# A change to a kernel

A Trainium2 kernel in raw Bass. Each change is traced through the code before it is run; then its result is given, and at the end why.

## The inputs

From the reference program:

~~~python
kernel_name = 'mk_gnn_ffn_d1_gnn_r8_70e40d'
~~~

The reference program's inputs, by name, type and shape:

~~~text
x: float32 [6250, 256]
src: int32 [206250]
dst: int32 [206250]
edge_type_8: int32 [206250]
L0_gnn_weight: float32 [8, 256, 256]
L0_gnn_h_bias: float32 [256]
L0_gnn_loop_weight: float32 [256, 256]
L0_ffn_attention_mask: float32 [8, 1, 1, 512]
L0_ffn_wr: float32 [256, 1]
L0_ffn_br: float32 [1]
L0_ffn_w1: float32 [256, 1024]
L0_ffn_b1: float32 [1024]
L0_ffn_w2: float32 [1024, 256]
L0_ffn_b2: float32 [256]
~~~

## The kernel

This version passes the check below. Parts that the changes do not touch are left out, as marked.

~~~python
import math
import concourse.bass as bass
from concourse import mybir
from contextlib import ExitStack
P = 128
F32 = mybir.dt.float32
BF16 = mybir.dt.bfloat16
I32 = mybir.dt.int32
ALU = mybir.AluOpType
ACT = mybir.ActivationFunctionType
AX = mybir.AxisListType
def gnn_ffn_program(nc, x, src, dst, edge_type, rel_w, h_bias, loop_w, wr, br, w1, b1, w2, b2, out):
    N, D = x.shape
    E = src.shape[0]
    R = rel_w.shape[0]
# ... lines 16 to 18 left out
    NB = -(-N // P)
    LAST = N - (NB - 1) * P
# ... lines 21 to 23 left out
    J = 3
    EP = 128
    GE = J * EP
    WHOLE_PAIR = J * P
    PAIRS_FULL = E // WHOLE_PAIR
    SLOTS = 8
    RING = 16
    STAGES = 2
    TURNS = (2, 3)
    LAG = 2
    AHEAD = 7
    NG_FULL = E // GE
    NG = -(-E // GE)
    NGT = -(-NG // 8) * 8
    LOAD = 8
    CONSTS = 7
    GT = 5
    ROW = GT * P
    W = P // R
    KR = KC * R
    OPEN = P + W
    WAIT_CLEAR = 3
    LOOP, LOOP_TAKE, CLOSE, CLEAR, RELATION, ENTER, DEVIATE, NORM = -1, 0, 1, 2, 2, 4, 5, 6
    TURN, TURN_TAKE, UP, GELU, DOWN, LEAVE = 7, 8, 9, 10, 12, 13
    TICKS = NG + LAG + LEAVE
    def closing_group(b):
        share = (b + 1) * P / N
        if share >= 1:
            return NG - 1
# ... lines 53 to 58 stand in the diff
    SELECTED = max(1, int(0.5 * N)) - 1
    SCALE = 0.7071067811865476
    EPS = 1e-5
    FFN_STEPS = 7
    BANK = 512
    assert NB == NCH * CH and NCH % 2 == 1 and NGT <= GT * P and W * R == P
    ctx = ExitStack()
    with ctx:
        def sb(name, shape, dt=F32):
            return ctx.enter_context(nc.sbuf_tensor(name, shape, dt))
        def sem(name):
            return ctx.enter_context(nc.semaphore(name))
# ... lines 71 to 74 left out
        acc = sb("acc", [P, NB, D])
# ... lines 76 to 79 left out
        gather_rows = sb("gather_rows", [P, NGT, J], I32)
        keys = sb("keys", [P, NGT, J], BF16)
        sums = sb("sums", [P, KR, 2 * OPEN])
        closed = sb("closed", [P, KR, P])
        onehot = sb("onehot", [P, SLOTS, J, P])
        hidden = sb("hidden", [P, HC, P])
        flat = acc[:, :, :].rearrange("p b d -> p (b d)")
        def edge_area(k):
# ... lines 88 to 99 stand in the diff
        chunk_rows = [ring_rows[:, c * CH:(c + 1) * CH, :] for c in range(NCH - 1)] + [closed_rows[:, 0:CH, :]]
        loop_sb = sb("loop_sb", [P, KC, D])
        normed_x = sb("normed_x", [P, D])
        normed_x_t = sb("normed_x_t", [P, KC, P])
        x_block = sb("x_block", [P, D])
        resid = sb("resid", [P, D])
        position = sb("position", [1, NGT], I32)
        stage = sb("stage", [P, STAGES, D])
# ... lines 108 to 114 stand in the diff
        stats = sb("stats", [P, 6])
        moments = sb("moments", [P, 2])
        deviation = sb("deviation", [P, 1])
        rstd = sb("rstd", [P, 1])
        eps = sb("eps", [P, 1])
        zero = sb("zero", [P, 1])
        one = sb("one", [P, 1])
# ... lines 122 to 124 left out
        bias_b = sb("bias_b", [P, D])
        b2_b = sb("b2_b", [P, D])
# ... lines 127 to 131 left out
        one_rows = one[:, 0:1].broadcast_to([P, P])
        def areas(of):
            at = [0]
            def take(n, dt=F32):
                a = of[:, at[0]:at[0] + n]
                at[0] += n
                return a if dt is F32 else a.bitcast(dt)
            return take
        general_rows_sb, general_messages = (closed[:, h * KR // 2:(h + 1) * KR // 2, :].rearrange("p k n -> p (k n)")
                                             for h in range(2))
        early = areas(hidden[:, :, :].rearrange("p m n -> p (m n)"))
        edge_src, edge_type_i, edge_dst = (early(J, I32) for _ in range(3))
        edge_type_f, edge_dst_f, shifted = (early(J) for _ in range(3))
        of_relation = early(R)
        block_first = early(NB)
# ... lines 147 to 153 stand in the diff
        before = rt(P)
        pick_counts, digits, candidates, reached = (rt(15) for _ in range(4))
        above_count, floor_, passed, quota, real, pad_key = (rt(1) for _ in range(6))
        tied, above, key_hi, key_lo, zeros, keep = (rt(NB) for _ in range(6))
        key_i, sign_i, half_i = (rt(NB, I32) for _ in range(3))
        tie_base = rt(NB + 1)
        banks = [ctx.enter_context(nc.psum_tensor(f"bank{i}", [P, BANK], F32)) for i in range(8)]
        columns = banks[7][:, 0:P]
        pads_set = sem("pads_set")
# ... lines 163 to 169 stand in the diff
        rel_in = sem("rel_in")
        small_in = sem("small_in")
        ffn_w_in = sem("ffn_w_in")
        norm_step = sem("norm_step")
        norm_deviation = sem("norm_deviation")
        norm_scaled = sem("norm_scaled")
# ... lines 176 to 178 left out
        acc_ready = sem("acc_ready")
# ... lines 180 to 182 left out
        bounds_set = sem("bounds_set")
# ... lines 184 to 187 left out
        src_f_ready = sem("src_f_ready")
        index_step = sem("index_step")
        keys_flat = sem("keys_flat")
# ... lines 191 to 193 left out
        bad_ready = sem("bad_ready")
        bad_total = sem("bad_total")
        row_step = sem("row_step")
# ... lines 197 to 238 left out
        full_tiles = NG_FULL // P
        rest = NG_FULL - full_tiles * P
        last_first = (NCH - 1) * CH
        last_whole = (N - last_first * P) // CH
        last_rest = N - last_first * P - last_whole * CH
        block = ctx.enter_context(nc.Block())
        @block.sync
        def _(sp):
            sp.wait_ge(pads_set, 1)
            sp.dma_start(src_s[:, 0:full_tiles, :], src[0:full_tiles * P * GE].rearrange("(t p e) -> p t e", p=P, e=GE)).then_inc(src_in, 16)
# ... lines 249 to 254 stand in the diff
                sp.wait_ge(norm_pool_ready, c + 1)
# ... lines 256 to 263 stand in the diff
                         allow_slow_non_contiguous=True).then_inc(small_in, 16)
            for k in range(KC):
                sp.dma_start(rel_sb[:, k, :].rearrange("p (r o) -> p r o", r=R),
                             rel_w[:, k * P:(k + 1) * P, :].rearrange("r p o -> p r o")).then_inc(rel_in, 16)
            sp.dma_start(w1_sb[:, :, :], w1.rearrange("(k p) h -> p k h", p=P)).then_inc(ffn_w_in, 16)
            sp.dma_start(w2_sb[:, :, :], w2.rearrange("(m p) d -> p m d", p=P)).then_inc(ffn_w_in, 16)
# ... lines 270 to 272 left out
            sp.wait_ge(stored, 16 * NCH)
            sp.dma_start(normed_x[:, :], table_blocks[0]).then_inc(normed_x_in, 16)
            sp.dma_start(x_block[:, :], x_blocks[0]).then_inc(x_block_in, 16)
            def keep_residual(b):
                sp.wait_ge(resid_ready, b + 1)
                sp.dma_start(residual_blocks[b], resid[:, :]).then_inc(resid_stored, 16)
            for b in range(1, NB):
                sp.wait_ge(loop_turned, b)
                sp.dma_start(normed_x[:, :], table_blocks[b]).then_inc(normed_x_in, 16)
                sp.wait_ge(agg_taken, b + 1)
                if b < NB - 1:
                    sp.dma_start(x_block[:, :], x_blocks[b]).then_inc(x_block_in, 16)
                else:
                    sp.dma_start(x_block[0:LAST, :], x[(NB - 1) * P:N, :]).then_inc(x_block_in, 16)
                keep_residual(b - 1)
            keep_residual(NB - 1)
            sp.wait_ge(summed, NG)
            sp.wait_ge(agg_ready, NB + 1)
            sp.wait_ge(resid_stored, 16 * NB)
            for c in range(NCH):
                sp.dma_start(chunk_rows[c], residual_chunks[c]).then_inc(resid_in[c], 16)
            for q in range(NB // 4):
                sp.wait_ge(output_ready, 4 * q + 4)
                sp.dma_start(out[4 * q * P:4 * (q + 1) * P, :].rearrange("(b p) d -> p b d", p=P),
                             acc[:, 4 * q:4 * q + 4, :]).then_inc(written, 16)
            sp.wait_ge(output_ready, NB)
            sp.dma_start(out[(NB - 1) * P:N, :], acc[0:LAST, NB - 1, :]).then_inc(written, 16)
            sp.wait_ge(written, 16 * (NB // 4 + 1))
        @block.gpsimd
        def _(pool):
            nc.gpsimd.memset(src_s[:, GT - 1, :], 0).then_inc(pads_set, 1)
# ... lines 304 to 307 left out
                pool.dma_start(chunk_rows[c], x_chunks[c]).then_inc(x_in[c], 16)
            pool.wait_ge(node_pad_set, 1)
            pool.dma_start(closed_rows[0:last_whole, 0:CH, :],
                           x[last_first * P:last_first * P + last_whole * CH, :].rearrange("(p v) d -> p v d", v=CH)).then_inc(x_last_in, 16)
            pool.dma_start(closed_rows[last_whole:last_whole + 1, 0:last_rest, :],
                           x[N - last_rest:N, :].rearrange("(p v) d -> p v d", p=1)).then_inc(x_last_in, 16)
# ... lines 314 to 324 stand in the diff
            nc.gpsimd.memset(one[:, :], 1.0).then_inc(consts, 1)
            nc.gpsimd.iota(iota0[:, :], [[1, P]], base=0, channel_multiplier=0,
                           allow_small_or_imprecise_dtypes=True).then_inc(consts, 1)
            nc.gpsimd.iota(part[:, :], [[0, 1]], base=0, channel_multiplier=1,
                           allow_small_or_imprecise_dtypes=True).then_inc(consts, 1)
            nc.gpsimd.iota(block_first[:, :], [[P, NB]], base=0, channel_multiplier=0,
                           allow_small_or_imprecise_dtypes=True).then_inc(consts, 1)
# ... lines 332 to 337 stand in the diff
                pool.wait_ge(norm_scaled, 2 * c + 2)
                pool.sem_inc(pool_carrier, 1)
                for v in range(ACT_TILES, CH):
# ... lines 341 to 354 stand in the diff
                    pool.wait_ge(summed, g - RING + 1)
                for j in range(J):
                    pool.indirect_dma_start(messages[0:EP, g % RING, j * D:(j + 1) * D], None, table,
                                            bass.IndirectOffsetOnAxis(ap=gather_rows[0:EP, g, j:j + 1], axis=0)).then_inc(gathered[g % RING], 16)
            pool.wait_ge(stored, 16 * NCH)
            pool.wait_ge(slab_taken, GT)
            pool.sem_inc(pool_carrier, 1)
# ... lines 362 to 365 left out
            def general_load(g, whole):
                for to, a in ((edge_src, src), (edge_type_i, edge_type), (edge_dst, dst)):
                    for first, n, parts in (((0, J, P),) if whole else ((0, (E - g * WHOLE_PAIR) // P, P),
                                                                       ((E - g * WHOLE_PAIR) // P, 1, (E - g * WHOLE_PAIR) % P))):
                        if n == 0 or parts == 0:
                            continue
                        piece = a[0:PAIRS_FULL * WHOLE_PAIR].rearrange("(g j p) -> g p j", p=P, j=J)[g] if whole else \
                            a[g * WHOLE_PAIR + first * P:g * WHOLE_PAIR + first * P + n * parts].rearrange("(j p) -> p j", p=parts)
                        pool.dma_start(to[0:parts, first:first + n], piece,
# ... lines 375 to 380 left out
            with pool.If(flag > 0):
                pool.sem_inc(general_added, 1)
                with pool.Fori(0, PAIRS_FULL) as g:
                    pool.wait_ge(general_added, g * NB + 1)
                    pool.sem_inc(pool_carrier, 1)
                    general_load(g, True)
                    pool.wait_ge(general_in, 48 * (g + 1))
                    pool.sem_inc(pool_carrier, 1)
# ... lines 389 to 398 left out
            for g in range(RING, NG):
                gather(g)
        @block.scalar
        def _(act):
            for s in (ffn_norm_t, ffn_gelu, slot_cleared):
                act.sem_inc(s, 1)
# ... lines 405 to 407 left out
            def norm_chunk(c):
                act.wait_ge(norm_scaled, 2 * c + 2)
                act.sem_inc(wait_carrier, 1)
                for v in range(ACT_TILES):
                    last = nc.scalar.activation(chunk_rows[c][:, v, :], chunk_rows[c][:, v, :], ACT.Identity,
                                                bias=chunk_shift[:, c, v:v + 1], scale=chunk_rstd[:, c, v:v + 1])
                last.then_inc(norm_ready, 1)
            def take_tables(kind):
                for n in range(kind * GT, (kind + 1) * GT):
                    k, t = n // GT, n % GT
                    to = (gather_rows, keys)[k]
                    width = min(P, NGT - t * P)
                    act.wait_ge(slab_turned, n + 1)
                    nc.scalar.activation(to[0:EP, t * P:t * P + width, :].rearrange("p g j -> p j g"),
                                         banks[n % 2][0:EP, 0:J * P].rearrange("p (j g) -> p j g", j=J)[:, :, 0:width],
                                         ACT.Copy).then_inc(slab_taken, 1)
            act.wait_ge(consts, CONSTS)
            deviate_chunk(0)
            for c in range(NCH):
                if c + 1 < NCH:
                    deviate_chunk(c + 1)
# ... lines 429 to 434 stand in the diff
                nc.scalar.activation(stage[:, g % STAGES, :], banks[g % STAGES][:, 0:D], ACT.Copy).then_inc(staged, 1)
            def close(b):
                act.wait_ge(carried, b + 1)
                act.wait_ge(agg_ready, b + 1)
                nc.scalar.activation(closed[:, :, :], sums[:, :, (b & 1) * OPEN:(b & 1) * OPEN + P], ACT.Copy).then_inc(closed_ready, 1)
            def clear(b):
                act.wait_ge(closed_ready, b + 1)
                nc.scalar.activation(sums[:, :, (b & 1) * OPEN:(b & 1) * OPEN + OPEN],
                                     zero[:, 0:1].unsqueeze(1).broadcast_to([P, KR, OPEN]), ACT.Copy).then_inc(slot_cleared, 1)
            def loop_take(b):
                act.wait_ge(loop_turned, b + 1)
                act.wait_ge(agg_ready, b + 1)
                nc.scalar.activation(normed_x_t[:, :, :].rearrange("p k n -> p (k n)"), banks[4][:, 0:D],
                                     ACT.Copy).then_inc(loop_t_ready, 1)
# ... lines 449 to 451 left out
            def ffn_turn_take(b):
                act.wait_ge(ffn_turned, b + 2)
                act.wait_ge(ffn_up, b + 1)
                nc.scalar.activation(normed_t[:, :, :].rearrange("p k n -> p (k n)"), banks[4][:, 0:D],
                                     ACT.Copy).then_inc(ffn_norm_t, 1)
            def ffn_activate(b, half):
                if half == 0:
                    act.wait_ge(ffn_up, b + 2)
                    act.wait_ge(ffn_down, b + 1)
                for m in range(half * HC // 2, (half + 1) * HC // 2):
                    last = nc.scalar.activation(hidden[:, m, :], banks[5 + m // 4][:, m % 4 * P:(m % 4 + 1) * P],
# ... lines 463 to 471 stand in the diff
                if g - CLOSE in closing:
                    close(closing[g - CLOSE])
                if g - CLEAR in closing:
                    clear(closing[g - CLEAR])
                if g - DEVIATE in closing:
# ... lines 477 to 485 left out
        def _(pe):
            for s in (ffn_turned, ffn_up, ffn_down, agg_ready):
                pe.sem_inc(s, 1)
            pe.wait_ge(consts, CONSTS)
            def turn_tables(k):
                slab = (src_f, key_s)[k]
                pe.wait_ge((src_f_ready, keys_flat)[k], 1)
                for t in range(GT):
                    n = k * GT + t
                    if n > 1:
                        pe.wait_ge(slab_taken, n - 1)
                    for j in range(J):
# ... lines 498 to 509 stand in the diff
            pe.wait_ge(tables_ready, 1)
            def general_pair(g):
                for j in range(J):
                    n = J * g + j
                    pe.wait_ge(general_rows, 16 * J * (g + 1))
                    pe.wait_ge(general_message, n + 1)
                    for k in range(KC):
                        last = nc.tensor.transpose(banks[5][:, k * P:(k + 1) * P],
                                                   general_rows_sb[:, j * D + k * P:j * D + (k + 1) * P], ident[:, :])
                    last.then_inc(general_turned, 1)
                    pe.wait_ge(general_t, n + 1)
                    for q in range(4):
                        for k in range(KC):
                            last = nc.tensor.matmul(banks[q][:, :], normed_t[:, k, :], rel_sb[:, k, q * BANK:(q + 1) * BANK],
                                                    start=(k == 0), stop=(k == KC - 1))
                    last.then_inc(general_products, 1)
                pe.wait_ge(general_message, J * g + J + 1)
                pe.sem_inc(wait_carrier, 1)
                with pe.Fori(0, NB) as b:
                    n = g * NB + b
                    pe.wait_ge(general_onehot, n + 1)
                    for j in range(J):
                        last = nc.tensor.matmul(banks[4][:, 0:D], onehot[:, SLOTS - 1, j, :], general_messages[:, j * D:(j + 1) * D],
                                                start=(j == 0), stop=(j == J - 1))
                    last.then_inc(general_summed, 1)
# ... lines 535 to 539 left out
            def sum_group(g):
# ... lines 541 to 544 left out
                for j in range(J):
                    last = nc.tensor.matmul(banks[g % STAGES][:, 0:D], onehot[0:EP, g % SLOTS, j, :],
                                            messages[0:EP, slot, j * D:(j + 1) * D], start=(j == 0), stop=(j == J - 1))
                last.then_inc(summed, 1)
            def turn_group(g):
# ... lines 550 to 552 left out
                for k in range(KC):
                    last = nc.tensor.transpose(banks[TURNS[g % 2]][:, k * P:(k + 1) * P],
                                               stage[:, g % STAGES, k * P:(k + 1) * P], ident[:, :])
                last.then_inc(turned, 1)
            def loop_turn(b):
                pe.wait_ge(normed_x_in, 16 * b + 16)
                pe.wait_ge(ffn_norm_t, b + 1)
                for k in range(KC):
                    last = nc.tensor.transpose(banks[4][:, k * P:(k + 1) * P], normed_x[:, k * P:(k + 1) * P], ident[:, :])
                last.then_inc(loop_turned, 1)
            def relation_products(b, k):
# ... lines 564 to 569 left out
                for r in range(R):
                    nc.tensor.matmul(banks[4][:, 0:D], closed[:, k * R + r, :], rel_sb[:, k, r * D:(r + 1) * D],
                                     start=(k == 0 and r == 0), stop=False)
                last = nc.tensor.matmul(banks[4][:, 0:D], normed_x_t[:, k, :], loop_sb[:, k, :],
                                        start=False, stop=(k == KC - 1))
                if k == KC - 1:
                    last.then_inc(agg_ready, 1)
            def ffn_turn(b):
                pe.wait_ge(ffn_norm, b + 1)
                for k in range(KC):
                    last = nc.tensor.transpose(banks[4][:, k * P:(k + 1) * P], normed[:, k * P:(k + 1) * P], ident[:, :])
                last.then_inc(ffn_turned, 1)
            def ffn_first(b, first=0, past=HC):
                if b == 0 and first == 0:
                    pe.wait_ge(ffn_w_in, 32)
                if first == 0:
                    pe.wait_ge(ffn_norm_t, b + 2)
                    pe.wait_ge(ffn_done, 2 * b + 1)
                for m in range(first, past):
                    for k in range(KC):
                        last = nc.tensor.matmul(banks[5 + m // 4][:, m % 4 * P:(m % 4 + 1) * P],
                                                w1_sb[:, k, m * P:(m + 1) * P], normed_t[:, k, :],
                                                start=(k == 0), stop=(k == KC - 1))
                if past == HC:
                    last.then_inc(ffn_up, 1)
            def ffn_second(b, first=0, past=HC):
                if first == 0:
                    pe.wait_ge(ffn_gelu, b + 2)
                for m in range(first, past):
                    last = nc.tensor.matmul(banks[5][:, 0:D], hidden[:, m, :], w2_sb[:, m, :],
                                            start=(m == 0), stop=(m == HC - 1))
                if past == HC:
                    last.then_inc(ffn_down, 1)
            for g in range(TICKS):
                if LAG <= g < NG + LAG:
                    turn_group(g - LAG)
                if g < NG:
# ... lines 607 to 618 left out
            for r in range(8):
# ... lines 620 to 624 left out
                nc.tensor.matmul(banks[0][:, 0:15], one_rows, pick_counts[:, :], start=True, stop=True).then_inc(counts_out, 1)
            pe.wait_ge(counts_in, 9)
            nc.tensor.matmul(banks[0][:, 0:1], one_rows, above_count[:, :], start=True, stop=True)
            nc.tensor.matmul(banks[1][:, 0:NB], one_rows, tied[:, :], start=True, stop=True)
            nc.tensor.matmul(banks[2][:, 0:NB], before[:, :], tied[:, :], start=True, stop=True).then_inc(counts_out, 1)
        @block.vector
        def _(dve):
            V = nc.vector
            count = {}
            for s in (agg_taken, ffn_done):
                dve.sem_inc(s, 1)
            def link(s, ins):
                count[s.name] = count.get(s.name, 0) + 1
                ins.then_inc(s, 1)
                dve.wait_ge(s, count[s.name])
            def moments_of(c):
# ... lines 641 to 643 left out
                dve.sem_inc(wait_carrier, 1)
                for v in range(CH):
                    V.bn_aggr(chunk_moments[:, c, v, :], chunk_stats[:, c, v, :]).then_inc(norm_step, 1)
            def factors_of(c):
                dve.wait_ge(norm_deviation, c + 1)
                V.reciprocal(chunk_rstd[:, c, :], chunk_deviation[:, c, :]).then_inc(norm_scaled, 1)
                dve.wait_ge(norm_scaled, 2 * c + 1)
                V.scalar_tensor_tensor(chunk_shift[:, c, :], chunk_moments[:, c, :, 0], -1.0, chunk_rstd[:, c, :], ALU.mult, ALU.mult).then_inc(norm_scaled, 1)
            def index(ins):
# ... lines 653 to 697 stand in the diff
                else:
                    dve.wait_ge(x_last_in, 32)
                moments_of(c)
            load_moments(0)
            for c in range(NCH):
# ... lines 703 to 711 stand in the diff
            dve.sem_inc(tables_ready, 1)
            def build(q):
                u = 2 * q % SLOTS
                V.tensor_tensor(onehot[0:EP, u:u + 2, :, :].rearrange("p u j c -> p (u j) c"),
                                columns[0:EP, :].unsqueeze(1).broadcast_to([EP, 2 * J, P]),
                                keys[0:EP, 2 * q:2 * q + 2, :].rearrange("p g j -> p (g j)").unsqueeze(2).broadcast_to([EP, 2 * J, P]),
                                ALU.is_equal).then_inc(onehot_ready, 1)
            V.tensor_copy(columns, iota0[:, :]).then_inc(columns_ready, 1)
            dve.wait_ge(columns_ready, 1)
            dve.wait_ge(slab_taken, 2 * GT)
            build(0)
# ... lines 723 to 729 stand in the diff
                    dve.wait_ge(general_rows, 16 * J * (g + 1))
                    V.tensor_copy(edge_type_f[:, :], edge_type_i[:, :]).then_inc(general_cast, 1)
                    V.tensor_copy(edge_dst_f[:, :], edge_dst[:, :]).then_inc(general_cast, 1)
                    dve.wait_ge(general_cast, (2 + J * R) * g + 3)
                    for j in range(J):
                        n = J * g + j
                        V.tensor_scalar(of_relation[:, :], iota0[:, 0:R], edge_type_f[:, j:j + 1], None, ALU.is_equal).then_inc(general_cast, 1)
                        dve.wait_ge(general_turned, n + 1)
                        V.tensor_copy(normed_t[:, :, :].rearrange("p k n -> p (k n)"), banks[5][:, 0:D]).then_inc(general_t, 1)
                        dve.wait_ge(general_products, n + 1)
                        for r in range(R):
                            done = (2 + J * R) * g + 3 + j * R + r + 1
                            dve.wait_ge(general_cast, done)
                            to = general_messages[:, j * D:(j + 1) * D]
                            product = banks[r // 2][:, r % 2 * D:(r % 2 + 1) * D]
                            if r == 0:
                                ins = V.tensor_scalar(to, product, of_relation[:, 0:1], None, ALU.mult)
                            else:
                                ins = V.scalar_tensor_tensor(to, product, of_relation[:, r:r + 1], to, ALU.mult, ALU.add)
                            ins.then_inc(general_message if r == R - 1 else general_cast, 1)
                        dve.wait_ge(general_message, n + 2)
                        dve.sem_inc(wait_carrier, 1)
                    with dve.Fori(0, NB) as b:
                        n = g * NB + b
                        dve.wait_ge(general_added, n + 1)
                        V.tensor_scalar(shifted[:, :], edge_dst_f[:, :], block_first[:, bass.ds(b, 1)], None,
                                        ALU.subtract).then_inc(general_shift, 1)
                        dve.wait_ge(general_shift, n + 1)
                        for j in range(J):
                            last = V.tensor_scalar(onehot[:, SLOTS - 1, j, :], iota0[:, :], shifted[:, j:j + 1], None, ALU.is_equal)
                        last.then_inc(general_onehot, 1)
                        dve.wait_ge(general_summed, n + 1)
                        V.scalar_tensor_tensor(acc[:, b, :], banks[4][:, 0:D], SCALE, acc[:, b, :],
                                               ALU.mult, ALU.add).then_inc(general_added, 1)
# ... lines 764 to 766 left out
            def load_places(g):
                registers = [dve.alloc_register(f"place{g + n}") for n in range(LOAD)]
                dve.load(registers, position[0:1, g:g + LOAD])
                return [dve.snap(register, donate=True, min_val=0, max_val=OPEN + P - 1) for register in registers]
            def add_group(g, places):
                dve.wait_ge(turned, g + 1)
                to = bass.ds(places[g % LOAD], W)
# ... lines 774 to 777 left out
                if g - 1 - WAIT_CLEAR in closed_at:
                    dve.wait_ge(slot_cleared, closed_at[g - 1 - WAIT_CLEAR] + 2)
                V.scalar_tensor_tensor(sums[:, :, to], banks[TURNS[g % 2]][:, 0:D].rearrange("p (n m) -> p n m", m=W),
                                       regular[:, 0:1], sums[:, :, to], ALU.mult, ALU.add).then_inc(sum_taken, 1)
            def carry(b):
                slot = (b & 1) * OPEN
                dve.wait_ge(sum_taken, closes[b] + 1)
                dve.wait_ge(slot_cleared, b + 1)
                V.tensor_tensor(sums[:, :, OPEN - slot:OPEN - slot + W], sums[:, :, slot + P:slot + P + W],
                                sums[:, :, OPEN - slot:OPEN - slot + W], ALU.add).then_inc(carried, 1)
# ... lines 788 to 790 left out
            def ffn_enter(b):
                dve.wait_ge(agg_ready, b + 2)
                dve.wait_ge(x_block_in, 16 * b + 16)
                V.scalar_tensor_tensor(x1[:, :], banks[4][:, 0:D], SCALE, x_block[:, :], ALU.mult, ALU.add).then_inc(agg_taken, 1)
                dve.wait_ge(agg_taken, b + 2)
                step(b, 1, V.tensor_tensor(x1[:, :], x1[:, :], acc[:, b, :], ALU.add))
                step(b, 2, V.bn_stats(stats[:, :], x1[:, :]))
                V.bn_aggr(moments[:, :], stats[:, :]).then_inc(ffn_step, 1)
            def ffn_normalize(b):
# ... lines 800 to 803 left out
                V.tensor_scalar(normed[:, :], x1[:, :], moments[:, 0:1], rstd[:, 0:1],
                                ALU.subtract, ALU.mult).then_inc(ffn_norm, 1)
# ... lines 806 to 808 left out
                V.tensor_tensor(resid[:, :], x1[:, :], normed[:, :], ALU.add).then_inc(resid_ready, 1)
                dve.wait_ge(resid_ready, b + 1)
                dve.sem_inc(ffn_step, 1)
                V.tensor_tensor_reduce(out=x1[:, :], in0=normed[:, :], in1=wr_b[:, :], scale=1.0, scalar=0.0,
                                       op0=ALU.mult, op1=ALU.add, accum_out=w_block[:, 0:1]).then_inc(ffn_step, 1)
                dve.wait_ge(ffn_step, FFN_STEPS * b + 6)
                V.tensor_scalar(w_all[:, b:b + 1], w_block[:, 0:1], br_b[:, 0:1], None, ALU.add).then_inc(ffn_step, 1)
            def ffn_leave(b):
                dve.wait_ge(ffn_step, FFN_STEPS * b + 7)
                dve.wait_ge(ffn_down, b + 2)
                V.tensor_tensor(acc[:, b, :], banks[5][:, 0:D], b2_b[:, :], ALU.add).then_inc(ffn_done, 1)
                dve.wait_ge(ffn_done, 2 * b + 2)
                V.tensor_scalar(acc[:, b, :], acc[:, b, :], w_all[:, b:b + 1],
                                None, ALU.mult).then_inc(ffn_done, 1)
            def routing_constants():
                link(pick_step, V.tensor_scalar(before[:, :], iota0[:, :], part[:, 0:1], None, ALU.is_gt))
                link(pick_step, V.memset(zeros[:, :], 0.0))
                link(pick_step, V.tensor_scalar(real[:, :], part[:, :], float(LAST), None, ALU.is_lt))
                link(pick_step, V.tensor_scalar(pad_key[:, :], real[:, :], 40000.0, -40000.0, ALU.mult, ALU.add))
# ... lines 828 to 838 stand in the diff
                    if n % LOAD == 0:
                        places = load_places(n)
                    add_group(n, places)
                    if n % 2 == 1 and n + AHEAD < NG:
                        build((n + AHEAD) // 2)
                if g in closing:
# ... lines 845 to 852 left out
            w_bits = w_all[:, :].bitcast(I32)
            link(pick_step, V.tensor_scalar(sign_i[:, :], w_bits, 31, 0x7FFFFFFF, ALU.arith_shift_right, ALU.bitwise_and))
# ... lines 855 to 857 left out
            link(pick_step, V.tensor_scalar(half_i[:, :], key_i[:, :], 0xFFFF, None, ALU.bitwise_and))
            link(pick_step, V.tensor_copy(key_lo[:, :], half_i[:, :]))
            link(pick_step, V.tensor_scalar(key_hi[:, NB - 1:NB], key_hi[:, NB - 1:NB], real[:, 0:1], pad_key[:, 0:1], ALU.mult, ALU.add))
            def radix_round(r, keys, shift):
                link(pick_step, V.tensor_scalar(candidates[:, :], digits[:, :], float(1 << shift), floor_[:, 0:1], ALU.mult, ALU.add))
                link(pick_step, V.tensor_tensor(compared[:, :, :], keys.unsqueeze(1).broadcast_to([P, 15, NB]),
                                                candidates[:, :].unsqueeze(2).broadcast_to([P, 15, NB]), ALU.is_ge))
                V.tensor_reduce(pick_counts[:, :], compared[:, :, :], AX.X, ALU.add).then_inc(counts_in, 1)
                dve.wait_ge(counts_out, r + 1)
                link(pick_step, V.tensor_scalar(reached[:, :], banks[0][:, 0:15], float(SELECTED), None, ALU.is_ge))
                link(pick_step, V.tensor_reduce(passed[:, :], reached[:, :], AX.X, ALU.add))
                link(pick_step, V.scalar_tensor_tensor(floor_[:, :], passed[:, :], float(1 << shift), floor_[:, :], ALU.mult, ALU.add))
            for r in range(4):
                radix_round(r, key_hi[:, :], 12 - 4 * r)
            link(pick_step, V.tensor_scalar(above[:, :], key_hi[:, :], floor_[:, 0:1], 65536.0, ALU.is_gt, ALU.mult))
            link(pick_step, V.tensor_scalar(tied[:, :], key_hi[:, :], floor_[:, 0:1], None, ALU.is_equal))
            link(pick_step, V.tensor_scalar(key_lo[:, :], key_lo[:, :], 1.0, None, ALU.add))
            link(pick_step, V.tensor_tensor(key_lo[:, :], key_lo[:, :], tied[:, :], ALU.mult))
            link(pick_step, V.tensor_tensor(key_lo[:, :], key_lo[:, :], above[:, :], ALU.add))
            link(pick_step, V.tensor_scalar(key_lo[:, :], key_lo[:, :], -1.0, None, ALU.add))
# ... lines 878 to 881 left out
            link(pick_step, V.tensor_scalar(above[:, :], key_lo[:, :], floor_[:, 0:1], None, ALU.is_gt))
            link(pick_step, V.tensor_scalar(tied[:, :], key_lo[:, :], floor_[:, 0:1], None, ALU.is_equal))
            V.tensor_reduce(above_count[:, :], above[:, :], AX.X, ALU.add).then_inc(counts_in, 1)
            dve.wait_ge(counts_out, 9)
            link(pick_step, V.tensor_scalar(quota[:, :], banks[0][:, 0:1], -1.0, float(SELECTED), ALU.mult, ALU.add))
            link(pick_step, V.tensor_copy(key_hi[:, :], banks[1][:, 0:NB]))
            link(pick_step, V.tensor_tensor_scan(tie_base[:, 1:NB + 1], key_hi[:, :], zeros[:, :], 0.0, ALU.add, ALU.add))
            link(pick_step, V.tensor_tensor(keep[:, :], banks[2][:, 0:NB], tie_base[:, 0:NB], ALU.add))
            link(pick_step, V.tensor_scalar(keep[:, :], keep[:, :], quota[:, 0:1], None, ALU.is_lt))
            link(pick_step, V.tensor_tensor(keep[:, :], keep[:, :], tied[:, :], ALU.mult))
            link(pick_step, V.tensor_tensor(keep[:, :], keep[:, :], above[:, :], ALU.add))
            dve.wait_ge(ffn_done, 2 * NB + 1)
            for b in range(NB):
# ... lines 895 to 897 left out
                V.scalar_tensor_tensor(acc[:, b, :], acc[:, b, :], keep[:, b:b + 1], chunk_rows[c][:, v, :],
                                       ALU.mult, ALU.add).then_inc(output_ready, 1)
_NAMES = ["x", "src", "dst", "edge_type_8", "L0_gnn_weight", "L0_gnn_h_bias", "L0_gnn_loop_weight",
# ... lines 901 to 917 left out
~~~

## The check

Each version is built for the chip and then run in the instruction-level simulator with its race detector on. The run must end, and the outputs must be finite and agree with the reference within bounds. A version can fail by a data race, a semaphore race, a deadlock, NaN or inf, wrong values, a read of memory that it has not written, or a refusal by the build. The simulator fills memory that was never written with NaN and refuses most reads of bytes that still belong to an earlier tile.

## Change 1, to the kernel above

~~~diff
--- before.py
+++ after.py
@@ -53,6 +53,7 @@
         spread = 5 * math.sqrt(E * share * (1 - share))
         return min(NG - 1, math.ceil((share * E + spread) / GE) - 1)
     closes = [closing_group(b) for b in range(NB)]
+    BOUNDS = 2 * NB + 1 - (closes[NB - 1] + 1 + WAIT_CLEAR >= NG)
     closed_at = {g: b for b, g in enumerate(closes)}
     closing = {g + LAG: b for b, g in enumerate(closes)}
     assert len(closing) == NB and NG % 2 == 0 and all(closes[b] + LEAVE < closes[b + 2] for b in range(NB - 2))
@@ -88,12 +89,6 @@
             return flat[:, k * GT * GE:(k + 1) * GT * GE]
         src_s, type_s, dst_s = (edge_area(k).bitcast(I32).rearrange("p (t e) -> p t e", t=GT) for k in range(3))
         src_f, key_s = (edge_area(k).rearrange("p (t e) -> p t e", t=GT) for k in (3, 4))
-        def row_area(k, dt=F32):
-            a = flat[0:1, k * ROW:(k + 1) * ROW]
-            return a if dt is F32 else a.bitcast(dt)
-        gmin_i, block_i = row_area(0, I32), row_area(1, I32)
-        offset_i, parity_i = row_area(2, I32), row_area(3, I32)
-        block_f, below, beyond = row_area(4), row_area(5), row_area(6)
         lowest_block, highest_block = (flat[0:1, 5 * GT * GE + k * ROW:5 * GT * GE + k * ROW + NG] for k in range(2))
         ring_rows = messages[:, :, :].rearrange("p s (v d) -> p (s v) d", d=D)
         closed_rows = closed[:, :, :].rearrange("p k n -> p (k n)").rearrange("p (v d) -> p v d", d=D)
@@ -108,7 +103,6 @@
         flag_i = sb("flag_i", [1, 1], I32)
         regular = sb("regular", [P, 1])
         bad = sb("bad", [P, 1])
-        violations = sb("violations", [1, 1])
         normed = sb("normed", [P, D])
         normed_t = sb("normed_t", [P, KC, P])
         x1 = sb("x1", [P, D])
@@ -147,7 +141,11 @@
         chunk_stats = early(NB * 6).rearrange("p (c v s) -> p c v s", c=NCH, v=CH)
         chunk_moments = early(NB * 2).rearrange("p (c v s) -> p c v s", c=NCH, v=CH)
         chunk_deviation, chunk_rstd, chunk_shift = (early(NB).rearrange("p (c v) -> p c v", c=NCH) for _ in range(3))
-        gmin, gspan = (early(GT) for _ in range(2))
+        gmin, block_f, offset_f = (early(GT) for _ in range(3))
+        gmin_i, block_i, parity_i, offset_i = (early(GT, I32) for _ in range(4))
+        bounds = early(2 * GT).rearrange("p (k t) -> p k t", k=2)
+        faults = early(3 * GT)
+        gspan, below, beyond = (faults[:, k * GT:(k + 1) * GT] for k in range(3))
         routing = sb("routing", [P, 15 * NB + P + 4 * 15 + 6 + 9 * NB + NB + 1])
         rt = areas(routing)
         compared = rt(15 * NB).rearrange("p (d b) -> p d b", d=15)
@@ -163,7 +161,12 @@
         node_pad_set = sem("node_pad_set")
         consts = sem("consts")
         src_in = sem("src_in")
-        edges_in = sem("edges_in")
+        dst_in = sem("dst_in")
+        type_in = sem("type_in")
+        bias_in = sem("bias_in")
+        bounds_clear = sem("bounds_clear")
+        bounds_turned = sem("bounds_turned")
+        offsets_ready = sem("offsets_ready")
         x_in = [sem(f"x_in{c}") for c in range(NCH - 1)]
         x_last_in = sem("x_last_in")
         loop_in = sem("loop_in")
@@ -249,6 +252,7 @@
             sp.dma_start(src_s[0:rest, full_tiles, :], src[full_tiles * P * GE:NG_FULL * GE].rearrange("(p e) -> p e", e=GE)).then_inc(src_in, 16)
             sp.dma_start(src_s[rest:rest + 1, full_tiles, 0:E - NG_FULL * GE],
                          src[NG_FULL * GE:E].rearrange("(p e) -> p e", p=1)).then_inc(src_in, 16)
+            sp.dma_start(bias_b[:, :], h_bias.rearrange("(o d) -> o d", o=1).broadcast_to([P, D])).then_inc(bias_in, 16)
             sp.dma_start(loop_sb[:, :, :], loop_w.rearrange("(k p) o -> p k o", p=P)).then_inc(loop_in, 16)
             def store(c):
                 sp.wait_ge(norm_ready, c + 1)
@@ -256,8 +260,7 @@
                 sp.dma_start(table_chunks[c], chunk_rows[c]).then_inc(stored, 16)
             for c in range(NCH):
                 store(c)
-            for to, a in ((bias_b, h_bias), (b2_b, b2)):
-                sp.dma_start(to[:, :], a.rearrange("(o d) -> o d", o=1).broadcast_to([P, D])).then_inc(small_in, 16)
+            sp.dma_start(b2_b[:, :], b2.rearrange("(o d) -> o d", o=1).broadcast_to([P, D])).then_inc(small_in, 16)
             sp.dma_start(wr_b[:, :], wr.rearrange("d o -> o d").broadcast_to([P, D])).then_inc(small_in, 16)
             sp.dma_start(br_b[:, :], br.rearrange("(o d) -> o d", o=1).broadcast_to([P, 1])).then_inc(small_in, 16)
             sp.dma_start(b1_col[:, :], b1.rearrange("(m p) -> p m", p=P),
@@ -314,11 +317,11 @@
             nc.gpsimd.memset(dst_s[:, GT - 1, :], -1).then_inc(pads_set, 1)
             nc.gpsimd.memset(type_s[:, GT - 1, :], 0).then_inc(pads_set, 1)
             pool.wait_ge(pads_set, 3)
-            for a, to in ((dst, dst_s), (edge_type, type_s)):
-                pool.dma_start(to[:, 0:full_tiles, :], a[0:full_tiles * P * GE].rearrange("(t p e) -> p t e", p=P, e=GE)).then_inc(edges_in, 16)
-                pool.dma_start(to[0:rest, full_tiles, :], a[full_tiles * P * GE:NG_FULL * GE].rearrange("(p e) -> p e", e=GE)).then_inc(edges_in, 16)
+            for a, to, landed in ((dst, dst_s, dst_in), (edge_type, type_s, type_in)):
+                pool.dma_start(to[0:rest, full_tiles, :], a[full_tiles * P * GE:NG_FULL * GE].rearrange("(p e) -> p e", e=GE)).then_inc(landed, 16)
                 pool.dma_start(to[rest:rest + 1, full_tiles, 0:E - NG_FULL * GE],
-                               a[NG_FULL * GE:E].rearrange("(p e) -> p e", p=1)).then_inc(edges_in, 16)
+                               a[NG_FULL * GE:E].rearrange("(p e) -> p e", p=1)).then_inc(landed, 16)
+                pool.dma_start(to[:, 0:full_tiles, :], a[0:full_tiles * P * GE].rearrange("(t p e) -> p t e", p=P, e=GE)).then_inc(landed, 16)
             nc.gpsimd.memset(ident[:, :], 0.0).then_inc(node_pad_set, 1)
             nc.gpsimd.memset(eps[:, :], EPS).then_inc(consts, 1)
             nc.gpsimd.memset(zero[:, :], 0.0).then_inc(consts, 1)
@@ -332,6 +335,14 @@
             pool.wait_ge(node_pad_set, 2)
             nc.gpsimd.affine_select(out=ident[:, :], in_=ident[:, :], compare_op=ALU.not_equal, fill=1.0,
                                     base=0, pattern=[[-1, P]], channel_multiplier=1).then_inc(consts, 1)
+            def set_bounds(k, of, lag):
+                for b in range(NB + 1):
+                    first = closes[b - 1] + 1 + lag if b else 0
+                    last = min(closes[b] + 1 + lag if b < NB else NG, NG)
+                    if first < last:
+                        nc.gpsimd.memset(of[:, first:last], float(b + k)).then_inc(bounds_set, 1)
+            nc.gpsimd.memset(bounds[:, 0, :], 0.0).then_inc(bounds_clear, 1)
+            nc.gpsimd.memset(bounds[:, 1, :], float(NB)).then_inc(bounds_clear, 1)
             pool.wait_ge(src_in, 16 * 3)
             nc.gpsimd.tensor_copy(src_f, src_s).then_inc(src_f_ready, 1)
             for c in range(NCH):
@@ -341,14 +352,11 @@
                     last = nc.gpsimd.tensor_scalar(chunk_rows[c][:, v, :], chunk_rows[c][:, v, :], chunk_rstd[:, c, v:v + 1],
                                                    chunk_shift[:, c, v:v + 1], ALU.mult, ALU.add)
                 last.then_inc(norm_pool_ready, 1)
+                if c == 1:
+                    set_bounds(0, lowest_block, 0)
+                if c == 3:
+                    set_bounds(1, highest_block, WAIT_CLEAR)
             nc.gpsimd.memset(sums[:, :, :], 0.0).then_inc(sums_clear, 1)
-            pool.wait_ge(src_f_ready, 1)
-            for k, of, lag in ((0, lowest_block, 0), (1, highest_block, WAIT_CLEAR)):
-                for b in range(NB + 1):
-                    first = closes[b - 1] + 1 + lag if b else 0
-                    last = min(closes[b] + 1 + lag if b < NB else NG, NG)
-                    if first < last:
-                        nc.gpsimd.memset(of[:, first:last], float(b + k)).then_inc(bounds_set, 1)
             last_row = pool.to_reg(NB * P - 1)
             def gather(g):
                 if g >= RING:
@@ -429,6 +437,15 @@
                 norm_chunk(c)
                 if c == 1:
                     take_tables(0)
+            def fill_acc(first, past):
+                nc.scalar.activation(acc[:, first:past, :], bias_b[:, :].unsqueeze(1).broadcast_to([P, past - first, D]),
+                                     ACT.Copy).then_inc(acc_ready, 1)
+            act.wait_ge(bias_in, 16)
+            act.wait_ge(src_f_ready, 1)
+            fill_acc(0, GT * GE // D)
+            fill_acc(-(-3 * GT * GE // D), 4 * GT * GE // D)
+            act.wait_ge(bounds_turned, 1)
+            fill_acc(-(-5 * GT * GE // D), NB)
             take_tables(1)
             def stage_group(g):
                 act.wait_ge(summed, g + 1)
@@ -463,9 +480,10 @@
                                                 ACT.Gelu_apprx_tanh, bias=b1_col[:, m:m + 1])
                 if half == 1:
                     last.then_inc(ffn_gelu, 1)
-            act.wait_ge(small_in, 16 * 5)
+            act.wait_ge(small_in, 16 * 4)
             act.wait_ge(tables_ready, 1)
-            nc.scalar.activation(acc[:, :, :], bias_b[:, :].unsqueeze(1).broadcast_to([P, NB, D]), ACT.Copy).then_inc(acc_ready, 1)
+            fill_acc(GT * GE // D, -(-3 * GT * GE // D))
+            fill_acc(4 * GT * GE // D, -(-5 * GT * GE // D))
             for g in range(TICKS):
                 if g < NG:
                     stage_group(g)
@@ -498,12 +516,19 @@
                         last = nc.tensor.transpose(banks[n % 2][0:EP, j * P:(j + 1) * P], slab[:, t, j * EP:(j + 1) * EP], ident[:, :])
                     last.then_inc(slab_turned, 1)
             turn_tables(0)
-            pe.wait_ge(keys_flat, 1)
+            pe.wait_ge(bounds_set, BOUNDS)
+            for k, of in ((0, lowest_block), (1, highest_block)):
+                for t in range(GT):
+                    n = min(P, NG - t * P)
+                    last = nc.tensor.matmul(banks[2][0:n, k * GT + t:k * GT + t + 1], of[:, t * P:t * P + n], one[0:1, 0:1],
+                                            start=True, stop=True)
+            last.then_inc(bounds_turned, 1)
+            turn_tables(1)
+            pe.wait_ge(offsets_ready, 1)
             for t in range(GT):
-                last = nc.tensor.matmul(banks[(4, 7)[t // 4]][0:1, t % 4 * P:(t % 4 + 1) * P], gmin[:, t:t + 1],
+                last = nc.tensor.matmul(banks[(4, 7)[t // 4]][0:1, t % 4 * P:(t % 4 + 1) * P], offset_f[:, t:t + 1],
                                         ident[:, :], start=True, stop=True)
             last.then_inc(spread, 1)
-            turn_tables(1)
             pe.wait_ge(bad_ready, 1)
             pe.wait_ge(slab_taken, 2 * GT)
             nc.tensor.matmul(banks[0][:, 0:1], one_rows, bad[:, :], start=True, stop=True).then_inc(bad_total, 1)
@@ -653,45 +678,45 @@
                 link(index_step, ins)
             def row(ins):
                 link(row_step, ins)
+            def bounds_stage():
+                dve.wait_ge(bounds_clear, 2)
+                dve.wait_ge(bounds_turned, 1)
+                turned_bounds = banks[2][:, 0:2 * GT].rearrange("p (k t) -> p k t", k=2)
+                index(V.tensor_copy(bounds[:, :, 0:GT - 1], turned_bounds[:, :, 0:GT - 1]))
+                index(V.tensor_copy(bounds[0:NG - (GT - 1) * P, :, GT - 1:], turned_bounds[0:NG - (GT - 1) * P, :, GT - 1:]))
             def index_stage():
-                dve.wait_ge(edges_in, 16 * 6)
+                dve.wait_ge(dst_in, 16 * 3)
                 last_tile = key_s[:, GT - 1, :]
                 index(V.tensor_scalar(last_tile, dst_s[:, GT - 1, :], 0.0, 16384.0, ALU.is_lt, ALU.mult))
                 index(V.tensor_tensor(last_tile, last_tile, dst_s[:, GT - 1, :], ALU.add))
                 whole = GT - 1
                 index(V.tensor_reduce(gmin[:, 0:whole], dst_s[:, 0:whole, :], AX.X, ALU.min))
                 index(V.tensor_reduce(gmin[:, whole:], key_s[:, whole:, :], AX.X, ALU.min))
+                index(V.tensor_scalar_min(gmin, gmin, float(N - 1)))
+                index(V.tensor_tensor(key_s, dst_s, gmin.unsqueeze(2).broadcast_to([P, GT, GE]), ALU.subtract))
+                dve.wait_ge(type_in, 16 * 3)
+                V.scalar_tensor_tensor(key_s, type_s, float(W), key_s, ALU.mult, ALU.add).then_inc(keys_flat, 1)
+            def offset_stage():
+                index(V.tensor_copy(gmin_i, gmin))
+                index(V.tensor_scalar(offset_i, gmin_i, P - 1, None, ALU.bitwise_and))
+                index(V.tensor_scalar(block_i, gmin_i, P.bit_length() - 1, None, ALU.logical_shift_right))
+                index(V.tensor_copy(block_f, block_i))
+                index(V.tensor_tensor(below, bounds[:, 0, :], block_f, ALU.is_gt))
+                index(V.tensor_tensor(beyond, block_f, bounds[:, 1, :], ALU.is_gt))
+                index(V.tensor_tensor(block_f, block_f, bounds[:, 0, :], ALU.max))
+                index(V.tensor_tensor(block_f, block_f, bounds[:, 1, :], ALU.min))
+                index(V.tensor_copy(block_i, block_f))
+                index(V.tensor_scalar(parity_i, block_i, 1, None, ALU.bitwise_and))
+                V.scalar_tensor_tensor(offset_f, parity_i, float(OPEN), offset_i, ALU.mult, ALU.add).then_inc(offsets_ready, 1)
+            def fault_stage():
                 index(V.tensor_reduce(gspan, dst_s, AX.X, ALU.max))
-                index(V.tensor_scalar_min(gmin, gmin, float(N - 1)))
                 index(V.tensor_tensor(gspan, gspan, gmin, ALU.subtract))
-                index(V.tensor_tensor(key_s, dst_s, gmin.unsqueeze(2).broadcast_to([P, GT, GE]), ALU.subtract))
-                V.scalar_tensor_tensor(key_s, type_s, float(W), key_s, ALU.mult, ALU.add).then_inc(keys_flat, 1)
                 index(V.tensor_scalar(gspan, gspan, float(W), None, ALU.is_ge))
-                index(V.tensor_reduce(bad[:, :], gspan, AX.X, ALU.add))
-            def window_stage():
-                dve.wait_ge(src_f_ready, 1)
+                V.tensor_reduce(bad[:, :], faults, AX.X, ALU.add).then_inc(bad_ready, 1)
+            def position_stage():
                 dve.wait_ge(spread, 1)
-                V.tensor_copy(gmin_i[:, 0:BANK], banks[4][0:1, :]).then_inc(row_step, 1)
-                V.tensor_copy(gmin_i[:, BANK:ROW], banks[7][0:1, 0:ROW - BANK]).then_inc(row_step, 1)
-                count[row_step.name] = 2
-                dve.wait_ge(row_step, 2)
-                row(V.tensor_scalar(offset_i, gmin_i, P - 1, None, ALU.bitwise_and))
-                row(V.tensor_scalar(block_i, gmin_i, P.bit_length() - 1, None, ALU.logical_shift_right))
-                row(V.tensor_copy(block_f, block_i))
-            def order_stage():
-                dve.wait_ge(bounds_set, 2 * NB + 1 - (closes[NB - 1] + 1 + WAIT_CLEAR >= NG))
-                row(V.tensor_tensor(below[:, 0:NG], lowest_block, block_f[:, 0:NG], ALU.is_gt))
-                row(V.tensor_tensor(beyond[:, 0:NG], block_f[:, 0:NG], highest_block, ALU.is_gt))
-                row(V.tensor_tensor(below[:, 0:NG], below[:, 0:NG], beyond[:, 0:NG], ALU.add))
-                row(V.tensor_reduce(violations[:, :], below[:, 0:NG], AX.X, ALU.add))
-                row(V.tensor_tensor(bad[0:1, :], bad[0:1, :], violations[:, :], ALU.add))
-                dve.sem_inc(bad_ready, 1)
-                row(V.tensor_tensor(block_f[:, 0:NG], block_f[:, 0:NG], lowest_block, ALU.max))
-                row(V.tensor_tensor(block_f[:, 0:NG], block_f[:, 0:NG], highest_block, ALU.min))
-                row(V.tensor_copy(block_i, block_f))
-                row(V.tensor_scalar(parity_i, block_i, 1, None, ALU.bitwise_and))
-                row(V.scalar_tensor_tensor(offset_i, parity_i, float(OPEN), offset_i, ALU.mult, ALU.add))
-                row(V.tensor_copy(position[:, :], offset_i[:, 0:NGT]))
+                row(V.tensor_copy(position[:, 0:BANK], banks[4][0:1, :]))
+                row(V.tensor_copy(position[:, BANK:NGT], banks[7][0:1, 0:NGT - BANK]))
             def load_moments(c):
                 if c < NCH - 1:
                     dve.wait_ge(x_in[c], 16)
@@ -703,9 +728,11 @@
                 if c + 1 < NCH:
                     load_moments(c + 1)
                 factors_of(c)
+            bounds_stage()
             index_stage()
-            window_stage()
-            order_stage()
+            offset_stage()
+            fault_stage()
+            position_stage()
             dve.wait_ge(bad_total, 1)
             row(V.tensor_scalar(regular[:, :], banks[0][:, 0:1], 0.0, None, ALU.is_equal))
             row(V.tensor_scalar(flag_i[:, :], regular[0:1, :], -1.0, 1.0, ALU.mult, ALU.add))
@@ -723,7 +750,7 @@
             dve.wait_ge(sums_clear, 1)
             flag = dve.value_load(flag_i[0:1, 0:1], min_val=0, max_val=1)
             with dve.If(flag > 0):
-                dve.wait_ge(acc_ready, 1)
+                dve.wait_ge(acc_ready, 5)
                 for s in (general_message, general_cast):
                     dve.sem_inc(s, 1)
                 def general_pair(g):
@@ -828,11 +855,11 @@
                 link(pick_step, V.tensor_scalar(digits[:, :], iota0[:, 0:15], 1.0, None, ALU.add))
                 link(pick_step, V.memset(tie_base[:, 0:1], 0.0))
                 link(pick_step, V.memset(floor_[:, :], -32768.0))
-            dve.wait_ge(small_in, 16 * 5)
+            dve.wait_ge(small_in, 16 * 4)
             routing_constants()
-            dve.wait_ge(acc_ready, 1)
             for q in range(1, (AHEAD + 1) // 2):
                 build(q)
+            dve.wait_ge(acc_ready, 5)
             for g in range(TICKS):
                 n = g - LAG
                 if 0 <= n < NG:
~~~

### Trace

1. Hunks in order.
 - `BOUNDS` names the old `bounds_set` total.
 - The one-partition row areas and `violations` go.
 - `gmin`, `block_f`, `offset_f`, four integer tiles, `bounds` and `faults` come from `early` (inside `hidden`).
 - `edges_in` splits into `dst_in` and `type_in`; `bias_in`, `bounds_clear`, `bounds_turned` and `offsets_ready` are new.
 - SP loads `bias_b` early, so `small_in` goes from 5 to 4 transfers.
 - Pool reorders the edge loads, clears `bounds`, and calls `set_bounds` at chunks 1 and 3.
 - ACT fills `acc` in five pieces.
 - PE turns the bounds into bank 2, then turns keys, then spreads `offset_f` into banks 4 and 7.
 - DVE computes offsets and faults in [P, 5] form, then copies `position`.
 - The `acc_ready` waits become 5, one of them after `build(q)`.

2. Sizes. Four banks of 512 hold R products of D with two per bank: R=8, D=256, KC=2, KR=16, W=16, OPEN=144. GT*GE=1920 and ROW=640. `position[:, BANK:NGT]` and the tile split put NG between 513 and 640. `closed_rows` has 2048/256=8 rows, so CH is at most 8. The bounds end at column 9600+640+NG, which needs NB above 42, so NCH is at least 7.

3. Do chunks 1 and 3 both exist, and does `bounds_set` reach `BOUNDS`? NCH of at least 7 contains both. `closes[NB-1]` is NG-1, so BOUNDS is 2*NB. Lag 0: b=NB has first=NG and is skipped, giving NB. Lag 3: b=NB is skipped too. The lower ranges use the same conditions and count as the removed loop, and the same total is demanded. The count agrees.

4. Does the earlier bound write touch live data? `lowest_block` is columns 9600..9600+NG and `highest_block` starts at 10240. Edge areas 0 to 4 end at 9600. The removed `src_f_ready` wait guarded none of these columns. Closed.

5. ACT fills versus edge areas, one at a time.
 - `fill_acc(0, 7)` covers columns 0..1791, inside `src_s`. Its only compute reader is `tensor_copy(src_f, src_s)`; ACT waits `src_f_ready`, and Pool had waited `src_in` 48.
 - The next start is `-(-5760//256)`, which Python evaluates as 23; the end is 30. Columns 5888..7679 are inside `src_f`. Its reader is PE `turn_tables(0)`. ACT ran `take_tables(0)` at c=1, whose last wait is `slab_turned` 5. The reads are complete.
 - The third starts at 38, column 9728, over the bounds. The readers are the ten matmuls, and the last increments `bounds_turned`, which ACT awaits.
 - `fill_acc(7, 23)` and `fill_acc(30, 38)` follow `tables_ready`, after all DVE use of `dst_s`, `type_s` and `key_s`; PE's read of `key_s` is covered because the bad total follows `slab_taken` 10.
 
 The ranges 0-7, 7-23, 23-30, 30-38, 38-NB cover every block once, giving five increments. Both DVE readers wait for 5.

6. Could the fill read `bias_b` too early? ACT waits `bias_in` 16, the single DMA. The remaining `small_in` transfers are b2, wr, br and b1: 64, as both changed waits ask.

7. PE bound turn: `banks[2][0:n, k * GT + t:...]`, lhsT [1,n], rhs `one[0:1, 0:1]`. Contraction is 1, operands start at partition 0, all are fp32, and the output is in PSUM. `one` is covered by `consts` 7. For t=0, n=128; t=4, n=NG-512, at columns 4 and 9. Does each `start=True` spoil its neighbours in the bank? The Trainium skill (PSUM) says it clears bits over the bank, not data, and nothing accumulates here. Values stay.

8. `bounds_stage` reads columns 0..3 and 5..8 on 128 partitions, then columns 4 and 9 on NG-512 partitions: exactly the written bytes. The other rows of tile 4 keep Pool's 0 and NB, ordered by `bounds_clear` 2. Bank 2 is next written by PE in `turn_group`, after `tables_ready`, so no reader collides.

9. Is there a wait cycle? PE `turn_tables(0)` needs Pool's `src_f` copy and ACT's c=1 takes. PE then needs Pool chunk 3, which needs `norm_scaled` 8 from DVE and deviations from ACT; the DVE chunk loop runs before `bounds_stage`, and its moments and factors need nothing of PE beyond `turn_tables(0)`, on which ACT's c=1 takes wait ahead of the chunk 3 deviation. ACT finishes its chunk loop and waits `bounds_turned`. DVE then produces `keys_flat`, PE turns the keys, and ACT takes them. `offset_stage` needs no PE output beyond the bounds, so `offsets_ready` arrives. `bad_ready` comes before DVE waits `spread`. PE's n=5 waits `slab_taken` 4, already met. No cycle appears.

10. Edge loads: three DMAs on each of `dst_in` and `type_in`; both waits ask the full 48. The regions are disjoint and follow `pads_set` 3. The skill (DMA) says only the full count means the data landed, and this is the full count. The first `key_s` computation uses only dst; `type_s` is read after its own wait.

11. Values. Group t*128+p has its minimum at `gmin[p,t]`, and its bound reaches the same cell. Masking, shifting, clamping and parity match the removed row arithmetic. Padding groups clamp to N-1, block NB-1, and give 0>block false and block>NB false: no false fault. `gspan` now subtracts after the max; an all-pad row yields -1-(N-1), below W. `faults` holds three complete [P,5] parts, so the sum over 15 plus the all-ones matmul gives the total. The largest offset is 144+127=271, equal to the load's `max_val`.

12. Is same-engine visibility kept on DVE? Every producer in `offset_stage` goes through `index`, which waits. The unlinked key STT is followed by work on `gmin`, not on `key_s`. `offset_f` and `bad` are consumed by PE behind their own semaphores. Both `position` copies are linked by `row`, so `dve.load` reads them finished; the vanished manual count of 2 matches two vanished increments.

13. Spread: `offset_f[:, t:t+1]` against `ident` gives 128 numbers per tile, 512 in bank 4 and 128 in bank 7. DVE copies 512 and NGT-512. `columns` overwrites bank 7 only after these linked copies. The PE bad matmul uses bank 0 after `slab_taken` 10, so ACT has left it.

14. `build(q)` before `acc_ready` writes `onehot` and reads `keys` and bank 7; `slab_taken` 10 and `columns_ready` cover it, and no `acc` byte is involved. The new `early` tiles add about 60 words. With NB near 49 the area is under 700 of at least 1024 words (eight hidden slices across banks 5 and 6), and gelu writes `hidden` only after `tables_ready`. Omitted lines are not judged.

15. Forecast: no fault was found on any printed path. The riskiest access is the early ACT fill of `src_f` blocks 23..29; the `slab_turned` 5 wait inside `take_tables(0)` closes it. The bound-column fill is closed by `bounds_turned`. The version is expected to pass.

Verdict before the run: it passes the check (chance of passing: 88 in 100).

### Result

The version passed the check. It also gave the right result on a Trainium2 chip.

## Why change 1 passed

A near version deadlocked:

~~~text
DeadlockException: Deadlock detected!
simulate(): machine quiescent with 27 timeline(s) still parked — deadlock:
  core 0 I-16121: parked on SemWait { wait: SyncWait { sync_type: semaphore, id: 119, ant_name: Some("small_in"), wait_mode: sem_ge_imm, wait_value: Some(80), wait_reg: None }, receive_overhead_ns: 7 }
  core 0 I-6112: parked on SemWait { wait: SyncWait { sync_type: semaphore, id: 171, ant_name: Some("summed"), wait_mode: sem_ge_imm, wait_value: Some(3), wait_reg: None }, receive_overhead_ns: 8 }
[cut]
~~~

From that version to this one:

~~~diff
--- before.py
+++ after.py
@@ -856,5 +856,5 @@
                 link(pick_step, V.memset(tie_base[:, 0:1], 0.0))
                 link(pick_step, V.memset(floor_[:, :], -32768.0))
-            dve.wait_ge(small_in, 16 * 5)
+            dve.wait_ge(small_in, 16 * 4)
             routing_constants()
             for q in range(1, (AHEAD + 1) // 2):
~~~

The easiest place to break was the count of `small_in`. The `h_bias` load moved to `bias_in`, so SP's remaining increments are b2, `wr`, `br` and `b1`: 4 transfers of 16, or 64. Both waits on it therefore had to drop from 80 to 64. DVE's line `dve.wait_ge(small_in, 16 * 4)` keeps this right.

The near version differs only in that line, which still says `16 * 5`. Its message shows I-16121 parked on `small_in` with `wait_value: Some(80)`, a value that 64 can never meet. `build(q)` for q from 1 stands behind the wait, so only `build(0)` has made one-hots, for groups 0 and 1. `summed` stops at 2, and I-6112 is parked on `summed` 3. That is likely ACT in `stage_group(2)`; the Pool gather of group 18 waits for the same value, and the message does not name the engine.

The rule comes from the code and the message: a wait must not ask more than all increments give. The early fills are also guarded: `src_f_ready`, the `slab_turned` wait in `take_tables(0)`, `bounds_turned` and `tables_ready` each precede the fill of the columns whose reads they finish.

The trace in hindsight. The forecast was right. Step 6 decided it: "b2, wr, br and b1: 64, as both changed waits ask", the exact count that the near version breaks. Step 15 ranked the ACT fill as riskiest, and its guard does hold.

Step 8 says "Bank 2 is next written by PE in `turn_group`"; if the flag is set, `general_pair` writes `banks[q]` with q=2 first, also behind `tables_ready`. Step 14 says "add about 60 words": the tiles total 60, but old `gmin` and `gspan` held 10, so the net growth is 50. Its "at least 1024 words" was a guess, since HC's definition is not printed. Step 12 says "Every producer in `offset_stage` goes through `index`"; the last one, which writes `offset_f`, does not, and is safe because only PE reads it, behind `offsets_ready`. Step 11 says "`gspan` now subtracts after the max", but the removed code used that order too.

Step 3 leaned on the removed loop for ranges whose `closes` values are not printed; the pass settles that count, and the order in step 9, for this input.

To carry over. When one DMA is moved from a shared semaphore to its own, recount the remaining increments and check the wait on every engine that uses the shared semaphore, here both ACT and DVE.
